# A change to a kernel

A Trainium2 kernel in raw Bass. Each change is traced through the code before it is run; then its result is given, and at the end why.

## The inputs

From the reference program:

~~~python
kernel_name = 'mk_gnn_ffn_d1_gnn_r32_88c1e4'
~~~

The reference program's inputs, by name, type and shape:

~~~text
x: float32 [3125, 256]
src: int32 [53125]
dst: int32 [53125]
L0_gnn_weight: float32 [256, 256]
L0_gnn_bias: float32 [256]
L0_ffn_U_i: float32 [256, 256]
L0_ffn_V_i: float32 [256, 256]
L0_ffn_b_i: float32 [256]
L0_ffn_U_f: float32 [256, 256]
L0_ffn_V_f: float32 [256, 256]
L0_ffn_b_f: float32 [256]
L0_ffn_U_c: float32 [256, 256]
L0_ffn_V_c: float32 [256, 256]
L0_ffn_b_c: float32 [256]
L0_ffn_U_o: float32 [256, 256]
L0_ffn_V_o: float32 [256, 256]
L0_ffn_b_o: float32 [256]
~~~

## The kernel

This version passes the check below. Parts that the changes do not touch are left out, as marked.

~~~python
from contextlib import ExitStack
import concourse.bass as bass
from concourse import mybir
F32 = mybir.dt.float32
I32 = mybir.dt.int32
U32 = mybir.dt.uint32
F16 = mybir.dt.float16
ALU = mybir.AluOpType
ACT = mybir.ActivationFunctionType
AX_X = mybir.AxisListType.X
P = 128
EPS = 1e-5
NODE_BLOCK = 125
RUN = 5
WINDOWS = 125
HOT_WINDOWS = 4
STEPS = 25
FIRST_GROUP = 2
HIDDEN = 24
# ... lines 20 to 25 stand in the diff
    H = U_i.shape[1]
    DH = D // P
    HH = H // P
    CHUNKS = N // STEPS
    NB = NODE_BLOCK
    BLOCKS = N // NB
# ... lines 32 to 47 left out
    X_CHUNK = 5
# ... lines 49 to 53 left out
    NORMS = [(0, 5), (5, 10), (10, 15), (15, 25)]
    B_LOW = 32
    CONSTS, LATER = 4, 6
    assert OUTS * HOT_WINDOWS == P and BLOCKS == NORMS[-1][1]
# ... lines 58 to 64 left out
    with ExitStack() as ctx:
        def sb(name, shape, dt=F32):
            return ctx.enter_context(nc.sbuf_tensor(name, shape, dt))
        def ps(name, shape, dt=F32):
            return ctx.enter_context(nc.psum_tensor(name, shape, dt))
        def sem(name):
            return ctx.enter_context(nc.semaphore(name))
# ... lines 72 to 84 left out
        dst_rows = early(EDGE_ROWS, EDGE_COLS, I32)
# ... lines 86 to 94 left out
        before = early(EDGE_ROWS, -(-ROW_PARTS * NW // 2), F16)[:, 0:ROW_PARTS * NW].rearrange("p (q w) -> p q w", q=ROW_PARTS)
        row_f = early(WIN_ROWS, WIN_BATCHES)
        row_i = early(WIN_ROWS, WIN_BATCHES, I32)
        in_row = early(WIN_ROWS, WIN_BATCHES)
        start_f = early(WIN_ROWS, WIN_BATCHES)
        start_i = early(WIN_ROWS, WIN_BATCHES, I32)
        win_edges = early(WIN_ROWS, WIN_BATCHES * WIN_EDGES * 2, I32).rearrange(
            "p (b e a) -> p b e a", b=WIN_BATCHES, a=2)
        row_thr = early(P, NW)
        win_rows = early(WIN_ROWS, WIN_BATCHES * ROW_LEN, I32).rearrange("p (b e) -> p b e", b=WIN_BATCHES)
# ... lines 105 to 116 left out
        LATE_KEYS = (3, 5)
        late_n = (LATE_KEYS[1] - LATE_KEYS[0]) * WIN_EDGES
        late_win = before_c[0:WIN_ROWS, 0:2 * late_n].bitcast(I32).rearrange("p (b e a) -> p b e a", a=2, e=WIN_EDGES)
# ... lines 120 to 129 left out
        g_dst = general(EDGE_COLS, I32)
        g_src = general(EDGE_COLS, I32)
# ... lines 132 to 134 left out
        g_src_now = general(2, I32)
# ... lines 136 to 145 left out
        iota = sb("iota", [P, P, 2], F16)
        covered = sb("covered", [P, 1])
        open_f = sb("open_f", [1, 1])
        open_i = sb("open_i", [1, 1], I32)
        ones = sb("ones", [P, 1])
# ... lines 151 to 154 left out
        minus_half = sb("minus_half", [P, 1])
# ... lines 156 to 162 left out
        w_exp = sb("w_exp", [P, 3], I32)
        w_scale = sb("w_scale", [P, 3])
        w_unscale = sb("w_unscale", [P, 3])
        w_half = sb("w_half", [P, 2])
        h16 = sb("h16", [P, 2, HH, CHUNKS], F16)
        gb = sb("gb", [P, 3, HH])
        gx_scale = sb("gx_scale", [P, 1])
        stats = sb("stats", [NB, BLOCKS, 6])
# ... lines 171 to 177 stand in the diff
        TB = 2
        z2T = sb("z2T", [P, 2, 2, DH, TB, NB], F16)
        n_half = COLS[0][1]
        gate = sb("gate", [P, 2, MT, n_half])
        ig = sb("ig", [P, 2, HH, n_half])
# ... lines 183 to 191 left out
        far_i = sb("far_i", [1, 1], I32)
        bank = [ps(f"bank{i}", [P, 512]) for i in range(8)]
        ps_count = [bank[2], bank[3], bank[4]]
        ps_sum = [bank[0], bank[1]]
        EARLY_SUMS = 8
        def sum_bank(turn):
            return bank[7] if turn == 0 else ps_sum[turn % 2]
        ps_zT = bank[5]
        ps_early = bank[7]
        ps_g = [bank[0], bank[1]]
        ps_x = [bank[2], bank[3]]
        ps_out = [bank[4], bank[6], bank[7]]
        ps_one = bank[5]
        KEY_ROUNDS = [(0, 1), (1, 3), LATE_KEYS]
        def edges_of(n):
            b0, b1 = KEY_ROUNDS[n]
            if KEY_ROUNDS[n] == LATE_KEYS:
# ... lines 209 to 217 left out
        def edges_at(a, b):
            slot = a if b == 0 else 2 * ((b - 1) % 2) + a
            return bank[7][:, slot * P:(slot + 1) * P]
# ... lines 221 to 229 left out
        table_set = sem("table_set")
# ... lines 231 to 244 left out
        keys_ready = sem("keys_ready")
# ... lines 246 to 254 left out
        w_hi = sem("w_hi")
        w_split = sem("w_split")
        b_hi = sem("b_hi")
        b_split = sem("b_split")
        uv_hi = sem("uv_hi")
# ... lines 260 to 266 stand in the diff
        stats_ready = sem("stats_ready")
        newton_seq = sem("newton_seq")
        aggregated = sem("aggregated")
        z_ready = sem("z_ready")
        zT_ps = sem("zT_ps")
        zT_hi = sem("zT_hi")
        zT_ready = sem("zT_ready")
        line_ps = sem("line_ps")
# ... lines 275 to 368 left out
        OUT_ALL = [(step, d) for step in range(STEPS) for d in range(HH)]
        PRODUCTS = [(0, 0), (1, 0), (0, 1)]
        SUM_AFTER = 4
        assert FULL == HIDDEN
        FINISH_AT, NORM_AT, TURN_AT, HIGH_AT, LOW_AT = 36, 55, 53, 54, 63
# ... lines 374 to 380 stand in the diff
            last = LAST_AT[place]
            if w in last:
                return BLOCKS - len(last) + last.index(w)
            if place != FINISH_AT:
                for b, later in enumerate(FIRST_LATER):
# ... lines 386 to 388 left out
            first = 0 if place == FINISH_AT else len(FIRST_LATER)
# ... lines 390 to 404 left out
        def gates_at(w, out=False):
            last = LAST_GATES_OUT if out else LAST_GATES
            def place(b, j1, u):
                if b in last:
                    return last[b][u]
                at = FIRST_GATES + FIRST_GATES_STEP * u if b == 0 else (j1 - 1) * BLOCKS + GATES_AT + GATES_STEP * u
                return at + (1 if out else 0)
            return [(b, (j0, j1), u) for b, (j0, j1) in enumerate(BATCHES) for u in range(UNITS)
                    if w == place(b, j1, u)]
# ... lines 414 to 416 left out
        LATE_O = bank[3]
# ... lines 418 to 449 left out
        def low_by_dve(t):
            return t >= BLOCKS - 4
        def lows_dve(t):
            return sum(low_by_dve(u) for u in range(t + 1))
        def lows_act(t):
# ... lines 455 to 461 stand in the diff
        assert len(HOTS_OF) == BLOCKS and sum(HOTS_OF) == OUTS
        def first_hots(j):
            return range(sum(HOTS_OF[:max(0, min(j, BLOCKS))]), sum(HOTS_OF[:max(0, min(j + 1, BLOCKS))]))
        def first_counts(j):
            return first_hots(j - HOTS_LATER)
# ... lines 467 to 471 left out
        def gates_bank(unit):
            return bank[4] if unit >= PAIRS * UNITS and unit < len(BATCHES) * UNITS and unit % 2 == 0 else bank[6]
# ... lines 474 to 497 left out
        def _(sp):
# ... lines 499 to 504 left out
            def load_x(c):
                js = slice(c * X_CHUNK, (c + 1) * X_CHUNK)
                for p0, p1 in SPLIT:
                    sp.dma_start(x_sb[p0:p1, js, :], x_steps[p0:p1, js, :]).then_inc(x_in[c], 16)
# ... lines 509 to 532 left out
            def store_out(t0, t1, done):
                for p0, p1 in SPLIT:
                    sp.dma_start(out_steps[p0:p1, t0:t1, :], x_sb[p0:p1, t0:t1, :]).then_inc(done, 16)
# ... lines 536 to 559 left out
        def _(pool):
            later = list(range(FIRST_GROUP, GROUPS_S))
            n_later = len(later)
            nc.gpsimd.iota(row_thr[:, 0:n_later * CHUNKS], pattern=[[RUN, n_later], [STEPS, CHUNKS]],
                           base=RUN * FIRST_GROUP, channel_multiplier=0,
                           allow_small_or_imprecise_dtypes=True).then_inc(iotas, 1)
            nc.gpsimd.iota(row_thr[:, n_later * CHUNKS:NW], pattern=[[RUN, GROUPS_S - n_later], [STEPS, CHUNKS]],
                           base=0, channel_multiplier=0, allow_small_or_imprecise_dtypes=True).then_inc(iotas, 1)
            nc.gpsimd.iota(col_thr[:, 0:n_later], pattern=[[RUN, n_later]], base=RUN * FIRST_GROUP,
                           channel_multiplier=STEPS, allow_small_or_imprecise_dtypes=True).then_inc(iotas, 1)
            nc.gpsimd.iota(col_thr[:, n_later:GROUPS_S], pattern=[[RUN, GROUPS_S - n_later]], base=0,
# ... lines 571 to 573 left out
            nc.gpsimd.memset(ones[:, :], 1.0).then_inc(consts, 1)
            nc.gpsimd.memset(ident[:, :], 0.0).then_inc(ident_zero, 1)
            pool.wait_ge(ident_zero, 1)
            nc.gpsimd.affine_select(out=ident[:, :], in_=ident[:, :], compare_op=ALU.not_equal, fill=1.0, base=0,
                                    pattern=[[-1, P]], channel_multiplier=1).then_inc(consts, 1)
# ... lines 579 to 584 stand in the diff
            nc.gpsimd.memset(edges_p[96:P, :], -1.0).then_inc(later_set, 1)
            pool.wait_ge(later_set, 1)
            nc.gpsimd.memset(ones16[:, :], 0.0).then_inc(ones_zero, 1)
            pool.wait_ge(ones_zero, 1)
            nc.gpsimd.memset(ones16[0:1, :], 1.0).then_inc(later_set, 1)
            nc.gpsimd.memset(ones16[B_LOW:B_LOW + 1, :], 1.0).then_inc(later_set, 1)
            pool.wait_ge(later_set, 3)
            nc.gpsimd.tensor_scalar(minus_one[:, :], ident[0:NB, 0:NB], -1.0, None, ALU.mult).then_inc(later_set, 1)
# ... lines 593 to 603 stand in the diff
                    to.rearrange("p e a -> p (e a)"), None, dst_src,
                    bass.IndirectOffsetOnAxis(ap=start_i[:, b:b + 1].bitcast(U32), axis=0),
                ).then_inc(win_edges_in[b], 16)
            nc.gpsimd.memset(counts[0][:, :, :, NB:P], 0.0).then_inc(later_set, 1)
            nc.gpsimd.memset(line[:, :, 2 * D:LINE], 1.0).then_inc(later_set, 1)
            pool.wait_ge(later_set, LATER)
            def first_norm(j):
                pool.wait_ge(rstd_ready, 1 + [j < j1 for j0, j1 in NORMS].index(True))
# ... lines 612 to 629 stand in the diff
                    roots[0] += 1
                    ins.then_inc(root_seq, 1)
                    pool.wait_ge(root_seq, roots[0])
                pool.wait_ge(variance_ready, turn + 1)
                link(nc.gpsimd.tensor_tensor(y, v, minus_half[0:NB, 0:1], ALU.pow))
                link(nc.gpsimd.tensor_scalar(t, y, v, y, ALU.mult, ALU.mult))
                link(nc.gpsimd.tensor_scalar(t, t, -0.5, 1.5, ALU.mult, ALU.add))
                nc.gpsimd.tensor_tensor(y, y, t, ALU.mult).then_inc(root_ready, 1)
            def early_old_part(t):
                if t == 1:
                    pool.wait_ge(e_start, 2)
                elif t >= SHARP:
                    pool.wait_ge(e_h, t - SHARP + 1)
# ... lines 643 to 653 stand in the diff
                    early_old_part(turn)
                root(turn, ORDER[turn])
            early_old_part(HIDDEN)
            def low_part(q, h, seen):
                c0, c1 = COLS[q]
# ... lines 659 to 662 left out
            def old_part(q, h, c):
                c0, c1 = COLS[q]
                nc.gpsimd.tensor_tensor(hc[:, q, :, 0:c1 - c0], h[:, :, c0:c1], c_st[:, c, :, c0:c1], ALU.mult
# ... lines 666 to 696 left out
            def run_round(done, starts):
# ... lines 698 to 704 left out
                low_part(0, h_start[:, :, :], done + starts)
                for r in range(RUN):
                    step(done + (starts + r), h_states[:, r - 1, :, :] if r else h_start[:, :, :],
                         h_states[:, r, :, :], r if r else C_START)
                with pool.Fori(1, GROUPS_S) as s:
                    for r in range(RUN):
                        step(s * RUN + (done + (starts + r)), h_step(s * RUN + (r - 1)), h_step(s * RUN + r), r)
            where_far(pool, general_blocks, run_round, None)
        @block.scalar
        def _(act):
            act.dma_start(w_sb[:, 0:DH * D].rearrange("p (d h) -> p d h", d=DH),
# ... lines 716 to 726 stand in the diff
                    act.wait_ge(zT_ps, j - 3)
                nc.scalar.activation(z[:, j % 4, :], x_sb[:, j, :], ACT.Identity, bias=shift[:, j:j + 1],
                                     scale=rstd[:, j:j + 1]).then_inc(z_ready, 1)
            def copy_keys(n):
                act.wait_ge(edges_ps, n + 1)
                for b in range(*KEY_ROUNDS[n]):
                    slot = 0 if b == 0 else 2 * ((b - 1) % 2)
                    nc.scalar.activation(
                        kp[:, b * OUTS:(b + 1) * OUTS, :, :].rearrange("p k a g -> p a k g"),
                        bank[7][:, slot * P:(slot + 2) * P].rearrange("p (a k g) -> p a k g", a=2, g=HOT_WINDOWS),
                        ACT.Copy).then_inc(keys_ready, 1)
            def line_high(t):
                act.wait_ge(line_ps, t + 1)
                nc.scalar.activation(line[:, t, D:2 * D], bank[t % 2][0:NB, 0:D], ACT.Copy).then_inc(line_hi, 1)
            def line_low(t):
                act.wait_ge(line_left, lows_act(t))
                nc.scalar.activation(line[:, t, 0:D], bank[t % 2][0:NB, 0:D], ACT.Copy).then_inc(line_low_act, 1)
# ... lines 744 to 754 left out
                n0, n = i - last, last + 1
                nc.scalar.activation(counts[g % 2][:, :, :, n0:n0 + n],
                                     ps_count[group % 3][0:NB, 0:n * KEYS].rearrange(
                                         "p (n r t) -> p r t n", n=n, r=RUN),
                                     ACT.Copy).then_inc(counted, 1)
# ... lines 760 to 780 stand in the diff
                    act.wait_ge(zT_ps, j + 1)
                    if j >= 3:
                        act.wait_ge(line_ps, j - 2)
                    nc.scalar.activation(zT[:, j % 3, 0, :, :],
                                         bank[5 + j % 2][:, 0:DH * NB].rearrange("p (d n) -> p d n", d=DH),
                                         ACT.Copy).then_inc(zT_hi, 1)
                if j in TURN_KEYS:
                    copy_keys(TURN_KEYS.index(j))
# ... lines 789 to 795 left out
            def gates_out(at, n):
                nonlocal tile
                if tile == 0:
                    act.wait_ge(gx_scales_ready, 4)
                    act.reg_load(gx_factor, gx_scale[0:1, 0:1].bitcast(I32))
# ... lines 801 to 823 left out
            def early_gate(t, m0, m1):
                act.wait_ge(e_ps, 2 * t - (1 if m0 == 0 else 0))
                if m0 > 0 and t >= SHARP:
                    act.wait_ge(e_h, t - SHARP + 1)
                nc.scalar.activation(gate_w[:, m0:m1, :],
                                     early_bank(t, m0)[:, 0:(m1 - m0) * CHUNKS].rearrange("p (m k) -> p m k", k=CHUNKS),
                                     ACT.Tanh, scale=gate_scale).then_inc(e_gate, 1)
# ... lines 831 to 837 stand in the diff
            for w in range(PLACES_END):
                if w + WINDOWS < NW:
                    counts_out(w + WINDOWS)
                if w == TURN_LATE_KEYS:
                    copy_keys(len(TURN_KEYS))
# ... lines 843 to 849 stand in the diff
                    n, u, w_from, w16 = uv_parts[UV_HIGH.index(w)]
                    nc.scalar.activation(w16[:, 0, :, n * H:(n + 1) * H], w_from[:, :, n, :], ACT.Copy,
                                         scale=uv_scale(n, u)).then_inc(uv_hi, 1)
                t = early_turn(w, E_SEED)
                if t:
# ... lines 855 to 868 left out
                for _, (j0, j1), u in gates_at(w, out=True):
                    gates_out(j0, j1 - j0)
# ... lines 871 to 890 left out
            def gate_ig(q, turn):
# ... lines 892 to 894 left out
                nc.scalar.activation(gate[:, q, 0:2 * HH, 0:n],
                                     ps_g[q][:, 0:2 * HH * n].rearrange("p (m k) -> p m k", k=n), ACT.Tanh,
                                     scale=gate_scale).then_inc(ig_gate[q], 1)
            def gate_o(q, turn):
# ... lines 899 to 901 left out
                nc.scalar.activation(gate[:, q, 2 * HH:MT, 0:n],
                                     ps_x[q][:, 0:HH * n].rearrange("p (m k) -> p m k", k=n), ACT.Tanh,
                                     scale=gate_scale).then_inc(o_gate[q], 1)
            def cell_tanh(q, turn, c, c0, c1):
                act.wait_ge(c_ready[q], turn)
                nc.scalar.activation(tc[:, q, :, 0:c1 - c0], c_st[:, c, :, c0:c1], ACT.Tanh,
# ... lines 908 to 945 left out
            def run_round(done, starts):
# ... lines 947 to 958 left out
                for q in range(2):
                    seed(q, first, done + 1)
                gates(0, 1, done + 1)
                for i in range(1, RUN * FIRST_GROUP):
                    turn = done + (1 + i)
# ... lines 964 to 967 left out
                with act.Fori(FIRST_GROUP, GROUPS_S) as s:
                    for r in range(RUN):
                        turn = s * RUN + (done + (1 + r))
                        seed(0, s * RUN + (r - RUN * FIRST_GROUP), turn)
                        gates(1, r, s * RUN + (done + r))
                        seed(1, s * RUN + (r - RUN * FIRST_GROUP), turn)
                        gates(0, (r + 1) % RUN, turn)
                gates(1, 0, done + STEPS)
            where_far(act, general_blocks, run_round, None)
        @block.tensor
        def _(pe):
            pe.wait_ge(col_set, 1)
            for k in range(ROW_PARTS):
                pe.wait_ge(before_ready, k + 1)
                for b in range(WIN_BATCHES):
                    mm = nc.tensor.matmul(bank[7][0:WIN_ROWS, b:b + 1], before[:, k, b * WIN_ROWS:(b + 1) * WIN_ROWS],
# ... lines 984 to 992 stand in the diff
                for n in range(n0, n1):
                    mm = nc.tensor.transpose(to[0:1, (n - n0) * P:(n - n0 + 1) * P], w_max[:, n:n + 1], ident[:, :])
                mm.then_inc(w_max_turned, 1)
            def spread_tops(n0, n1, to, times):
                pe.wait_ge(w_max_one, times)
                nc.tensor.matmul(to[:, 2 * P:2 * P + n1 - n0], ones_row[:, :], w_one[:, n0:n1], start=True, stop=True
# ... lines 999 to 1001 left out
            turn_tops(0, 1, bank[4], 1)
            keep_busy(WARM_TOPS)
            spread_tops(0, 1, bank[4], 1)
            keep_busy(WARM_FIRST)
            def turn_keys(n):
                b0, b1 = KEY_ROUNDS[n]
                pe.wait_ge(edges_placed, n + 1)
                if n:
                    pe.wait_ge(keys_ready, b0)
                if KEY_ROUNDS[n] == LATE_KEYS:
# ... lines 1012 to 1025 left out
                                 start=True, stop=True).then_inc(count_ps, 1)
            def sums(turn, s):
                of = counts[turn // RUN % 2][:, turn % RUN, s, :]
                nc.tensor.matmul(sum_bank(turn)[:, 0:D + 1], of, line[:, s, D:2 * D + 1],
                                 start=(s == 0), stop=False, skip_group_check=True)
                return nc.tensor.matmul(sum_bank(turn)[:, 0:D], of, line[:, s, 0:D],
# ... lines 1032 to 1043 stand in the diff
                    mm.then_inc(zT_ps, 1)
                for k in first_counts(j):
                    for w in range(windows_of(k), windows_of(k + 1)):
# ... lines 1047 to 1052 stand in the diff
                        pe.wait_ge(w_split, 1)
                        pe.wait_ge(b_split, 1)
                    if t >= 2 and low_by_dve(t - 2):
                        pe.wait_ge(line_low_dve, lows_dve(t - 2))
                    elif t >= 2:
                        pe.wait_ge(line_low_act, lows_act(t - 2))
                    nc.tensor.matmul(bank[t % 2][0:NB, 0:D], ones16[:, :], b16[:, :], start=True, stop=False)
                    parts = [(d, w_part, z_part) for w_part, z_part in PRODUCTS for d in range(DH)]
                    for n, (d, w_part, z_part) in enumerate(parts):
                        mm = nc.tensor.matmul(bank[t % 2][0:NB, 0:D], zT[:, t % 3, z_part, d, :],
                                              W16[:, w_part, d, :], start=False, stop=(n == len(parts) - 1))
                    mm.then_inc(line_ps, 1)
                t = j - 3
                if t >= 0 and not low_by_dve(t):
                    pe.wait_ge(line_hi, t + 1)
# ... lines 1068 to 1073 stand in the diff
                if j == BLOCKS + 2:
                    pe.wait_ge(counted, OUTS)
                    pe.wait_ge(keys_ready, KEY_ROUNDS[len(TURN_KEYS) - 1][1])
                    pe.wait_ge(later_set, LATER)
                    pe.wait_ge(line_low_act, lows_act(EARLY_SUMS - 1))
# ... lines 1079 to 1129 left out
            def early_product(to, m0, m1, v_part, h_part):
                for m in range(m0, m1):
                    for d in range(HH):
                        mm = nc.tensor.matmul(to[:, (m - m0) * CHUNKS:(m - m0 + 1) * CHUNKS],
# ... lines 1134 to 1139 left out
            def set_bits(have=()):
                for q, (c0, c1) in enumerate(COLS):
                    for to, m in ((ps_g[q], 2 * HH), (ps_x[q], HH)):
                        if any(to is b for b in have):
                            continue
                        mm = nc.tensor.matmul(to[:, 0:m * (c1 - c0)], V16[:, 0, 0, 0:P],
                                              V16[:, 0, 0, 0:m * (c1 - c0)], start=True, stop=True)
                mm.then_inc(bits_set, 1)
            for w in range(PLACES_END):
# ... lines 1149 to 1154 left out
                if w == TURN_LATE_KEYS:
                    turn_keys(len(TURN_KEYS))
                if w == 108:
                    pe.wait_ge(keys_ready, WIN_BATCHES)
# ... lines 1159 to 1176 left out
                for b, (j0, j1), u in gates_at(w):
                    gates_x(j1 - j0, b % 2, j1)
# ... lines 1179 to 1193 left out
                t = block_at(w, TURN_AT)
# ... lines 1195 to 1197 left out
            nc.tensor.matmul(ps_one[0:1, 0:1], covered[:, :], ones[:, 0:1], start=True, stop=True
                             ).then_inc(covered_ps, 1)
            def multiply(q, m0, m1, to, part, last):
# ... lines 1201 to 1203 left out
                for m in range(m0, m1):
                    for d in range(HH):
                        mm = nc.tensor.matmul(
                            to[:, m % (2 * HH) * n:(m % (2 * HH) + 1) * n], V16[:, v_part, d, m * P:(m + 1) * P],
# ... lines 1208 to 1238 left out
            for t in range(HIDDEN + 1, DONE + 1):
                n = t - HIDDEN
                for q in range(2):
                    full_products(q, n, n - 1, n)
                    for step, d in out_parts(t, q):
                        if (step, d) == (STEPS - 1, 1):
                            for a in range(NEAR_TESTS):
                                pe.wait_ge(near_ready, a + 1)
                                mm = nc.tensor.matmul(ps_one[0:1, 0:1], near[:, a:a + 1], ones[:, 0:1],
# ... lines 1248 to 1250 left out
            def general_block(j):
# ... lines 1252 to 1270 left out
                nc.tensor.matmul(ps_count[0][0:1, 0:1], covered[:, :], ones[:, 0:1], start=True, stop=True
# ... lines 1272 to 1280 left out
            def run_round(done, starts):
# ... lines 1282 to 1284 left out
                for r in range(RUN):
                    step(done + (starts + r), done + (1 + r))
                with pe.Fori(1, GROUPS_S) as s:
                    for r in range(RUN):
                        step(s * RUN + (done + (starts + r)), s * RUN + (done + (1 + r)))
# ... lines 1290 to 1294 left out
        def _(dve):
# ... lines 1296 to 1302 left out
            def link(ins):
                counted_op(ins)
                settle()
            def to_root(j0, j1):
                return nc.vector.tensor_scalar(var_eps[:, j0:j1], mv[:, j0:j1, 1], EPS, None, ALU.add)
            def rounded(t):
                link(nc.vector.tensor_scalar(t, t, ROUND, None, ALU.add))
                link(nc.vector.tensor_scalar(t, t, ROUND, None, ALU.subtract))
            def floor_of(to, t, n):
                link(nc.vector.tensor_scalar(to, t, 1.0 / n, -(n - 1) / (2.0 * n), ALU.mult, ALU.add))
                rounded(to)
            dve.wait_ge(iotas, 4)
            dve.wait_ge(dst_rows_in, 16 * len(SPLIT))
            link(nc.vector.tensor_copy(first_row, dst_rows[:, 0:EDGE_COLS:ROW_LEN]))
# ... lines 1317 to 1325 left out
            def chunk_stats(j0, j1):
                for j in range(j0, j1):
# ... lines 1328 to 1330 left out
            def chunk_to_root(n):
                j0, j1 = NORMS[n]
                for j in range(j0, j1):
                    dve.wait_ge(stats_ready, j + 1)
                    nc.vector.bn_aggr(mv[:, j, :], stats[:, j, :]).then_inc(aggregated, 1)
                dve.wait_ge(aggregated, j1)
                to_root(j0, j1).then_inc(var_ready, 1)
            def chunk_deviation(n):
                js = slice(*NORMS[n])
                ve, y, r = var_eps[:, js], rstd[:, js], newton[:, js]
                def done(ins):
                    nonlocal newtons
# ... lines 1343 to 1350 stand in the diff
                done(nc.vector.tensor_tensor(y, y, r, ALU.mult))
                nc.vector.scalar_tensor_tensor(out=shift[:, js], in0=mv[:, js, 0], scalar=-1.0, in1=y,
                                               op0=ALU.mult, op1=ALU.mult).then_inc(rstd_ready, 1)
            newtons = 0
            def top(n0, n1, of, times):
# ... lines 1356 to 1358 left out
            def scales(n0, n1, scale_to, of, times):
                dve.wait_ge(w_max_all, times)
                link(nc.vector.tensor_scalar(w_exp[:, n0:n1], of[:, 2 * P:2 * P + n1 - n0].bitcast(I32), 0x7F800000, None,
                                             ALU.bitwise_and))
                nc.vector.tensor_scalar(w_unscale[:, n0:n1].bitcast(I32), w_exp[:, n0:n1], -float(scale_to << 23), None,
                                        ALU.add).then_inc(unscales_ready, 1)
                nc.vector.tensor_scalar(w_scale[:, n0:n1].bitcast(I32), w_exp[:, n0:n1], -1.0,
                                        float((127 + 127 + scale_to) << 23), ALU.mult, ALU.add).then_inc(scales_ready, 1)
            def x_scales():
                dve.wait_ge(scales_ready, 2)
                dve.wait_ge(unscales_ready, 2)
                nc.vector.tensor_scalar(w_half[:, :], w_scale[:, 1:3], 0.5, None, ALU.mult).then_inc(scales_ready, 1)
                nc.vector.tensor_scalar(w_unscale[:, 2:3], w_unscale[:, 2:3], 0.5, None, ALU.mult
                                        ).then_inc(unscales_ready, 1)
                nc.vector.scalar_tensor_tensor(out=gx_scale[:, :], in0=w_unscale[:, 1:2], scalar=2.0,
                                               in1=w_scale[:, 2:3], op0=ALU.mult, op1=ALU.mult
                                               ).then_inc(gx_scales_ready, 1)
                for n in range(3):
                    nc.vector.tensor_scalar(gb[:, n, :], gb[:, n, :], w_scale[:, 2:3], 2.0 if n == 1 else 1.0,
                                            ALU.mult, ALU.mult).then_inc(gx_scales_ready, 1)
            def split_weights():
                dve.wait_ge(w_hi, 1)
                nc.vector.scalar_tensor_tensor(out=W16[:, 1, :, :],
                                               in0=w_sb[:, 0:DH * D].rearrange("p (d h) -> p d h", d=DH),
                                               scalar=w_scale[:, 0:1], in1=W16[:, 0, :, :], op0=ALU.mult,
# ... lines 1384 to 1386 left out
                nc.vector.scalar_tensor_tensor(out=b16[low, :], in0=w_sb[low, DH * D:(DH + 1) * D],
                                               scalar=w_scale[low, 0:1], in1=b16[low, :], op0=ALU.mult,
                                               op1=ALU.subtract).then_inc(b_split, 1)
            def window_starts(n):
                b0, b1 = KEY_ROUNDS[n]
                for b in range(b0, b1):
                    dve.wait_ge(win_rows_in[b], 16)
                    counted_op(nc.vector.scalar_tensor_tensor(
                        out=win_rows_f[:, b, :], in0=win_rows[:, b, :], scalar=col_thr[:, b:b + 1],
                        in1=ones[0:WIN_ROWS, 0:1].to_broadcast([WIN_ROWS, ROW_LEN]), op0=ALU.is_lt, op1=ALU.mult,
                        accum_out=in_row[:, b:b + 1]))
                settle()
                link(nc.vector.scalar_tensor_tensor(out=start_f[:, b0:b1], in0=row_f[:, b0:b1], scalar=float(ROW_LEN),
                                                    in1=in_row[:, b0:b1], op0=ALU.mult, op1=ALU.add))
                nc.vector.tensor_scalar(start_i[:, b0:b1], start_f[:, b0:b1], float(E - WIN_EDGES), None, ALU.min
                                        ).then_inc(starts_known, 1)
            def edge_places(n):
                b0, b1 = KEY_ROUNDS[n]
# ... lines 1405 to 1408 left out
                link(nc.vector.tensor_scalar(chunk, of_src, 1.0 / STEPS, -(STEPS - 1) / (2.0 * STEPS), ALU.mult, ALU.add))
                link(nc.vector.tensor_scalar(chunk, chunk, ROUND, None, ALU.add))
                link(nc.vector.tensor_scalar(chunk, chunk, ROUND, None, ALU.subtract))
# ... lines 1412 to 1416 left out
                nc.vector.scalar_tensor_tensor(out=key, in0=key, scalar=float(STEPS), in1=of_src,
                                               op0=ALU.mult, op1=ALU.add).then_inc(edges_placed, 1)
            def one_hots(k):
                if k % OUTS == 0:
                    dve.wait_ge(keys_ready, k // OUTS + 1)
# ... lines 1422 to 1425 left out
                nc.vector.tensor_tensor(hots[:, k % RING, :, :, 0:KEYS, :].rearrange("p a h n g -> p (a h) n g"),
                                        iota[:, 0:KEYS, :].unsqueeze(1).to_broadcast(of),
                                        pairs.unsqueeze(2).to_broadcast(of), ALU.is_equal).then_inc(hot_ready, 1)
            rows_ps = bank[7][0:WIN_ROWS, 0:WIN_BATCHES]
# ... lines 1430 to 1437 left out
            top(0, 1, bank[4], 1)
            chunk_stats(2, 3)
            scales(0, 1, 6, bank[4], 1)
# ... lines 1441 to 1446 left out
            def zT_low(t):
                dve.wait_ge(zT_hi, t + 1)
                nc.vector.tensor_tensor(zT[:, t % 3, 1, :, :],
                                        bank[5 + t % 2][:, 0:DH * NB].rearrange("p (d n) -> p d n", d=DH),
                                        zT[:, t % 3, 0, :, :], ALU.subtract).then_inc(zT_ready, 1)
            def line_low(t):
                dve.wait_ge(line_hi, t + 1)
                nc.vector.tensor_tensor(line[:, t, 0:D], bank[t % 2][0:NB, 0:D], line[:, t, D:2 * D],
# ... lines 1455 to 1494 left out
            def finish(j, turn):
# ... lines 1496 to 1499 left out
                link(nc.vector.tensor_scalar(inv[:, :], number, 1.0, w_scale[0:NB, 0:1], ALU.max, ALU.mult))
                link(nc.vector.reciprocal(inv[:, :], inv[:, :]))
                nc.vector.scalar_tensor_tensor(out=x_sb[:, j, :], in0=sum_bank(turn)[0:NB, 0:D], scalar=inv[:, 0:1],
                                               in1=x_sb[:, j, :], op0=ALU.mult, op1=ALU.add).then_inc(x1_ready, 1)
                dve.wait_ge(x1_ready, turn + 1)
# ... lines 1505 to 1511 stand in the diff
                nc.vector.tensor_scalar(z2[:, turn % 2, :], x_sb[:, j, :], mv[:, j, 0:1], rstd[:, j:j + 1],
                                        ALU.subtract, ALU.mult).then_inc(z2_ready, 1)
            def second_low(turn, buf, pos):
                dve.wait_ge(z2T_hi, turn + 1)
                nc.vector.tensor_tensor(z2T[:, buf, 1, :, pos, :],
                                        ps_zT[:, 0:DH * NB].rearrange("p (d n) -> p d n", d=DH),
                                        z2T[:, buf, 0, :, pos, :], ALU.subtract).then_inc(z2T_ready, 1)
            def count_covered():
                def key_test(to, value, op):
                    link(nc.vector.tensor_scalar(to.rearrange("p (k g) -> p k g", g=HOT_WINDOWS), kp[:, :, KEY, :],
                                                 value, None, op))
                key_test(inside, 0.0, ALU.is_ge)
                key_test(low_key, float(KEYS), ALU.is_lt)
                link(nc.vector.tensor_tensor(inside, inside, low_key, ALU.mult))
                nc.vector.tensor_reduce(covered[:, :], inside, AX_X, ALU.add).then_inc(covered_ready, 1)
# ... lines 1527 to 1533 left out
            def early_cell(t):
                dve.wait_ge(e_gate, 2 * t - 1)
                nc.vector.scalar_tensor_tensor(out=ig_w, in0=gate_w[:, 0:HH, :], scalar=1.0,
                                               in1=gate_w[:, HH:2 * HH, :], op0=ALU.add, op1=ALU.mult
# ... lines 1538 to 1540 left out
                of, to = early_cols(t)
                nc.vector.scalar_tensor_tensor(out=c_st[:, c_after(t), :, to], in0=hc_w[:, :, of], scalar=0.5,
                                               in1=ig_w[:, :, of], op0=ALU.mult, op1=ALU.add).then_inc(e_c, 1)
            def early_state(t):
                dve.wait_ge(e_tc, t)
                of, to = early_cols(t)
                state = nc.vector.scalar_tensor_tensor(out=h16[:, 0, :, to], in0=gate_w[:, 2 * HH:MT, of], scalar=1.0,
                                                       in1=tc_w[:, :, of], op0=ALU.add, op1=ALU.mult)
# ... lines 1549 to 1555 left out
            def early_exact(t):
                if t == HIDDEN:
                    dve.wait_ge(line_stored, 16)
                to = h_after(t) if t == HIDDEN else h_start[:, :, :]
                nc.vector.scalar_tensor_tensor(out=to, in0=gate_w[:, 2 * HH:MT, :], scalar=1.0, in1=tc_w,
                                               op0=ALU.add, op1=ALU.mult).then_inc(e_h, 1)
                if t + 1 < FULL:
                    return
# ... lines 1564 to 1570 stand in the diff
                    one_hots(group + HOTS_AHEAD)
                if w in weights_work:
                    weights_work[w]()
                b = block_at(w, FINISH_AT)
                if b is not None:
                    finish(ORDER[b], b)
                b = block_at(w, NORM_AT)
# ... lines 1578 to 1583 left out
                if w in UV_LOW:
                    n = UV_LOW[w]
                    m, u, w_from, w16 = uv_parts[n]
                    dve.wait_ge(uv_hi, n + 1)
                    nc.vector.scalar_tensor_tensor(out=w16[:, 1, :, m * H:(m + 1) * H], in0=w_from[:, :, m, :],
                                                   scalar=uv_scale(m, u),
                                                   in1=w16[:, 0, :, m * H:(m + 1) * H], op0=ALU.mult,
# ... lines 1591 to 1600 left out
            def new_part(q, turn):
# ... lines 1602 to 1604 left out
                nc.vector.scalar_tensor_tensor(out=ig[:, q, :, 0:n], in0=gate[:, q, 0:HH, 0:n], scalar=1.0,
                                               in1=gate[:, q, HH:2 * HH, 0:n], op0=ALU.add, op1=ALU.mult
                                               ).then_inc(ig_ready[q], 1)
            def cell(q, turn, c, c0, c1):
                dve.wait_ge(ig_ready[q], turn)
                nc.vector.scalar_tensor_tensor(out=c_st[:, c, :, c0:c1], in0=hc[:, q, :, 0:c1 - c0], scalar=0.5,
                                               in1=ig[:, q, :, 0:c1 - c0], op0=ALU.mult, op1=ALU.add
                                               ).then_inc(c_ready[q], 1)
            def state(q, to, n):
                return nc.vector.scalar_tensor_tensor(out=to, in0=gate[:, q, 2 * HH:MT, 0:n], scalar=1.0,
                                                      in1=tc[:, q, :, 0:n], op0=ALU.add, op1=ALU.mult)
# ... lines 1616 to 1653 left out
            def test_near(new, old, k0, k1, bound):
                a = near_tests[0]
                near_tests[0] += 1
                nc.vector.scalar_tensor_tensor(out=near_hits[:, a, :, 0:k1 - k0], in0=new[:, :, k0:k1], scalar=bound,
                                               in1=old[:, :, k0 + 1:k1 + 1], op0=ALU.add,
# ... lines 1659 to 1669 left out
            def add_out(step, d):
# ... lines 1671 to 1674 left out
                nc.vector.scalar_tensor_tensor(out=x_sb[:, step, cols], in0=ps_out[n % len(ps_out)][0:CHUNKS, 0:P],
                                               scalar=0.5, in1=x_sb[:, step, cols], op0=ALU.mult, op1=ALU.add
                                               ).then_inc(out_ready, 1)
            dve.wait_ge(sum_ps, BLOCKS)
            link(nc.vector.memset(h_start[:, :, 0:1], 0.0))
            for q in range(2):
                nc.vector.sem_inc(lo_ready[q], 1)
            for t in range(HIDDEN + 1, DONE + 1):
# ... lines 1683 to 1703 left out
                if n == 1:
                    dve.wait_ge(covered_ps, 1)
                    link(nc.vector.tensor_scalar(open_f[:, :], ps_one[0:1, 0:1], float(E), None, ALU.not_equal))
                    link(nc.vector.tensor_copy(open_i[:, :], open_f[:, :]))
# ... lines 1708 to 1713 left out
            nc.vector.tensor_scalar(far_i[:, :], ps_one[0:1, 0:1], float(P * 4 * HH * (CHUNKS - 1)), open_f[:, :],
# ... lines 1715 to 1717 left out
            def general_block(j):
                link(nc.vector.tensor_scalar(g_rel, g_key, -float(j * P), None, ALU.add))
                def one(e, b):
# ... lines 1721 to 1724 left out
                    nc.vector.tensor_scalar(g_hot[:, b, :], iota[0:EDGE_ROWS, :, 0], g_rel[:, bass.ds(e, 1)], None,
# ... lines 1726 to 1732 left out
            def general_blocks():
# ... lines 1734 to 1736 left out
                for of, row_length in ((g_src, NB), (g_dst, P)):
                    link(nc.vector.tensor_copy(g_rel, of))
                    floor_of(g_chunk, g_rel, STEPS)
                    link(nc.vector.scalar_tensor_tensor(out=g_rel, in0=g_chunk, scalar=-float(STEPS), in1=g_rel,
                                                        op0=ALU.mult, op1=ALU.add))
                    link(nc.vector.scalar_tensor_tensor(out=g_key, in0=g_rel, scalar=float(row_length), in1=g_chunk,
                                                        op0=ALU.mult, op1=ALU.add))
# ... lines 1744 to 1752 left out
            def run_round(done, starts):
                for q in range(2):
                    dve.wait_ge(h_ready[q], done + starts - 1)
                dve.wait_ge(lo_ready[0], done + starts - 1)
# ... lines 1757 to 1762 left out
                for q, (c0, c1) in enumerate(COLS):
                    dve.wait_ge(h_ready[q], done + starts)
                    nc.vector.tensor_scalar(h16[:, 0, :, c0:c1], h_start[:, :, c0:c1], 1.0, None, ALU.mult
# ... lines 1766 to 1775 left out
                for r in range(RUN):
                    for q in range(2):
                        step(q, done + (1 + r), h_states[:, r, :, :], (r + 1) % RUN)
                with dve.Fori(1, GROUPS_S) as s:
                    for r in range(RUN):
                        for q in range(2):
                            step(q, s * RUN + (done + (1 + r)), h_step(s * RUN + r), (r + 1) % RUN)
# ... lines 1783 to 1811 left out
~~~

## The check

Each version is built for the chip and then run in the instruction-level simulator with its race detector on. The run must end, and the outputs must be finite and agree with the reference within bounds. A version can fail by a data race, a semaphore race, a deadlock, NaN or inf, wrong values, a read of memory that it has not written, or a refusal by the build. The simulator fills memory that was never written with NaN and refuses most reads of bytes that still belong to an earlier tile. The race detector takes semaphore waits and drains, with what follows from them, as order. Queue order serves between TensorE's matmuls and transposes, except in the row-tile case below; on another engine it does not order a compute instruction's write after an earlier compute instruction's read, whatever the distance. It also counts as data races, when nothing orders them, two engines on one PSUM bank and 32-partition quadrant, reads included; two matmuls from different row tiles of one tiling mode into one bank and quadrant; and two Pool instructions in which different Q7 cores both read or both write the same 16 partitions, the cores being counted from each operand's start partition. A wait on an engine's compute instruction covers its earlier compute instructions. Most reads of SBUF or PSUM bytes last written under another tensor's name are refused, padding included.

## Change 1, to the kernel above

~~~diff
--- before.py
+++ after.py
@@ -20,6 +20,7 @@
 SHARP = 21
 FULL = 24
 STATE_TOL = 2.0 ** -18
+RSQRT_GUESS = 0x5F3759DF
 def kernel_body(nc, x, src, dst, dst_src, w_gnn, b_gnn, U_i, V_i, b_i, U_c, V_c, b_c, U_o, V_o, b_o, out):
     N, D = x.shape
     E = src.shape[0]
@@ -171,7 +172,6 @@
         mv = sb("mv", [NB, BLOCKS, 2])
         rstd = sb("rstd", [NB, BLOCKS])
         var_eps = sb("var_eps", [NB, BLOCKS])
-        sd = sb("sd", [NB, BLOCKS])
         newton = sb("newton", [NB, BLOCKS])
         shift = sb("shift", [NB, BLOCKS])
         z2 = sb("z2", [NB, 2, D])
@@ -260,7 +260,8 @@
         uv_split = sem("uv_split")
         rstd_ready = sem("rstd_ready")
         var_ready = sem("var_ready")
-        sqrt_ready = sem("sqrt_ready")
+        power_ready = sem("power_ready")
+        half_set = sem("half_set")
         variance_ready = sem("variance_ready")
         root_seq = sem("root_seq")
         root_ready = sem("root_ready")
@@ -374,7 +375,7 @@
         GATES_AT, GATES_STEP = 62, 8
         FIRST_LATER = (12, 11, 8)
         FIRST_GATES, FIRST_GATES_STEP, FIRST_TURN_LATER = 99, 4, 3
-        LAST_AT = {FINISH_AT: (561, 580, 605, 630), NORM_AT: (575, 587, 622, 632), TURN_AT: (576, 588, 625, 632),
+        LAST_AT = {FINISH_AT: (561, 580, 605, 630), NORM_AT: (575, 587, 622, 632), TURN_AT: (576, 588, 625, 635),
                    HIGH_AT: (577, 588, 625, 637), LOW_AT: (579, 589, 626, 634)}
         PLACES_END = 650
         def block_at(w, place):
@@ -455,7 +456,8 @@
             return t + 1 - lows_dve(t)
         PLACE_KEYS, TURN_KEYS = (4, 8), (5, 11)
         HOTS_FROM, HOTS_LATER = 6, 3
-        WARM_TOPS, WARM_FIRST, WARM_EACH = 8, 21, 1
+        WARM_TOPS, WARM_FIRST, WARM_EACH, WARM_KEYS = 8, 21, 1, 8
+        WARM_TURN, WARM_LINE = {14: 5, 15: 7}, {6: 3, 12: 4, 14: 3}
         HOTS_AHEAD = 3
         FIRST_HOTS = OUTS + HOTS_AHEAD
         HOTS_OF = [0] * HOTS_FROM + [2, 2, 1, 2, 1, 1, 1] + [2] * 11 + [0]
@@ -579,6 +581,13 @@
             nc.gpsimd.iota(iota[:, :, :], pattern=[[1, P], [0, 2]], base=0, channel_multiplier=0,
                            allow_small_or_imprecise_dtypes=True).then_inc(consts, 1)
             nc.gpsimd.memset(ones_row[:, :], 1.0).then_inc(consts, 1)
+            nc.gpsimd.memset(minus_half[:, :], -0.5).then_inc(half_set, 1)
+            pool.wait_ge(half_set, 1)
+            def first_power(n):
+                j0, j1 = NORMS[n]
+                pool.wait_ge(var_ready, n + 1)
+                nc.gpsimd.tensor_tensor(rstd[:, j0:j1], var_eps[:, j0:j1], minus_half[0:NB, 0:1].to_broadcast([NB, j1 - j0]),
+                                        ALU.pow).then_inc(power_ready, 1)
             pool.wait_ge(consts, 4)
             pool.wait_ge(before_ready, ROW_PARTS)
             nc.gpsimd.memset(late_edges[96:P, :], -1.0).then_inc(late_pads, 1)
@@ -593,11 +602,15 @@
             pool.wait_ge(later_set, 4)
             pool.wait_ge(rows_known, 1)
             for b in range(WIN_BATCHES):
+                if b == 2:
+                    first_power(0)
                 pool.indirect_dma_start(
                     win_rows[:, b, :], None, dst.rearrange("(r c) -> r c", c=ROW_LEN),
                     bass.IndirectOffsetOnAxis(ap=row_i[:, b:b + 1].bitcast(U32), axis=0),
                 ).then_inc(win_rows_in[b], 16)
             for b in range(WIN_BATCHES):
+                if b == 1:
+                    first_power(1)
                 pool.wait_ge(starts_known, 1 + [b < b1 for b0, b1 in KEY_ROUNDS].index(True))
                 to = win_edges[:, b, :, :] if b < LATE_KEYS[0] else late_win[:, b - LATE_KEYS[0], :, :]
                 pool.indirect_dma_start(
@@ -612,18 +625,19 @@
                 pool.wait_ge(zT_ps, j - 3)
                 nc.gpsimd.tensor_scalar(z[:, j % 4, :], x_sb[:, j, :], rstd[:, j:j + 1], shift[:, j:j + 1],
                                         ALU.mult, ALU.add).then_inc(z_pool, 1)
+            first_power(2)
             for j in range(BLOCKS):
+                if j == NORMS[3][0]:
+                    first_power(3)
                 if z_by_pool(j):
                     first_norm(j)
-            nc.gpsimd.memset(minus_half[:, :], -0.5).then_inc(root_seq, 1)
             nc.gpsimd.memset(h16[:, 0, :, :], 0.0).then_inc(e_start, 1)
             pool.wait_ge(edges_ps, len(TURN_KEYS))
             for b in range(*LATE_KEYS):
                 pool.wait_ge(win_edges_in[b], 16)
             pool.wait_ge(line_ps, BLOCKS)
             nc.gpsimd.memset(counts[1][:, :, :, NB:P], 0.0).then_inc(pads_set, 1)
-            roots = [1]
-            pool.wait_ge(root_seq, 1)
+            roots = [0]
             def root(turn, j):
                 y, t, v = rstd[:, j:j + 1], newton[:, j:j + 1], var_eps[:, j:j + 1]
                 def link(ins):
@@ -643,11 +657,11 @@
                 else:
                     pool.wait_ge(e_hi, t - 1)
                 nc.gpsimd.tensor_tensor(hc_w, h_start[:, :, :] if t >= SHARP else h16[:, 0, :, :], c_st[:, c_before(t), :, :], ALU.mult).then_inc(e_hc, 1)
-            for turn in range(BLOCKS):
+            for turn in range(BLOCKS - 1):
                 if turn == 3:
                     pool.wait_ge(edges_ps, len(KEY_ROUNDS))
                     nc.gpsimd.memset(c_st[:, :, :, :], 0.0).then_inc(e_start, 1)
-                if 3 <= turn < BLOCKS - 1:
+                if turn >= 3:
                     early_old_part(turn - 2)
                 if turn == BLOCKS - 2:
                     early_old_part(turn - 1)
@@ -716,11 +730,6 @@
                           w_gnn.rearrange("(a p) h -> p a h", p=P)).then_inc(w_in, 16)
             with nc.allow_non_contiguous_dma("bias to every partition"):
                 act.dma_start(w_sb[:, DH * D:(DH + 1) * D], b_gnn.partition_broadcast(P)).then_inc(w_in, 16)
-            def deviation(n):
-                j0, j1 = NORMS[n]
-                act.wait_ge(table_set, 1)
-                act.wait_ge(var_ready, n + 1)
-                nc.scalar.activation(sd[:, j0:j1], var_eps[:, j0:j1], ACT.Sqrt).then_inc(sqrt_ready, 1)
             def first_norm(j):
                 act.wait_ge(rstd_ready, 1 + [j < j1 for j0, j1 in NORMS].index(True))
                 if j >= 4:
@@ -760,21 +769,14 @@
             gate_scale = act.alloc_register("gate_scale")
             gx_factor = act.alloc_register("gx_factor")
             act.wait_ge(consts, 1)
-            nc.scalar.activation(sd[0:1, 0:1], ones[0:1, 0:1], ACT.Sqrt).then_inc(table_set, 1)
+            nc.scalar.activation(tc[0:1, 0, 0, 0:1], ones[0:1, 0:1], ACT.Tanh).then_inc(table_set, 1)
             act.wait_ge(scales_ready, 1)
             nc.scalar.activation(W16[:, 0, :, :], w_sb[:, 0:DH * D].rearrange("p (d h) -> p d h", d=DH), ACT.Copy,
                                  scale=w_scale[:, 0:1]).then_inc(w_hi, 1)
             nc.scalar.activation(b16[:, :], w_sb[0:B_LOW + 1, DH * D:(DH + 1) * D], ACT.Copy,
                                  scale=w_scale[0:B_LOW + 1, 0:1]).then_inc(b_hi, 1)
-            deviation(0)
             first_norm(0)
             for j in range(BLOCKS + 3):
-                if j == 3:
-                    deviation(1)
-                if j == 7:
-                    deviation(2)
-                if j == 13:
-                    deviation(3)
                 if j + 1 < BLOCKS and not z_by_pool(j + 1):
                     first_norm(j + 1)
                 if j < BLOCKS:
@@ -831,7 +833,7 @@
             def early_tanh(t):
                 of, to = early_cols(t)
                 if t == 1:
-                    act.wait_ge(table_set, 2)
+                    act.wait_ge(table_set, 1)
                 act.wait_ge(e_c, t)
                 nc.scalar.activation(tc_w[:, :, of], c_st[:, c_after(t), :, to], ACT.Tanh, scale=0.5).then_inc(e_tc, 1)
             UV_HIGH = (56, 62, 68, 74, 80, 86)
@@ -843,7 +845,6 @@
                 if w == 97:
                     act.wait_ge(unscales_ready, 3)
                     act.reg_load(gate_scale, w_unscale[0:1, 2:3].bitcast(I32))
-                    nc.scalar.activation(tc[0:1, 0, 0, 0:1], ones[0:1, 0:1], ACT.Tanh).then_inc(table_set, 1)
                 if w in UV_HIGH:
                     if w == UV_HIGH[0]:
                         act.wait_ge(scales_ready, 3)
@@ -984,9 +985,9 @@
                                           ones_col[0:EDGE_ROWS, 0:1], start=(k + b == 0), stop=(k == ROW_PARTS - 1),
                                           skip_group_check=True)
             mm.then_inc(before_ps, 1)
-            def keep_busy(n):
+            def keep_busy(n, to=bank[3][:, 0:2 * P]):
                 for _ in range(n):
-                    nc.tensor.matmul(bank[3][:, 0:2 * P], iota[:, :, 0], iota[:, :, :].rearrange("p n g -> p (n g)"),
+                    nc.tensor.matmul(to, iota[:, :, 0], iota[:, :, :].rearrange("p n g -> p (n g)"),
                                      start=True, stop=True)
             def turn_tops(n0, n1, to, times):
                 pe.wait_ge(w_max_ready, times)
@@ -1032,12 +1033,13 @@
                                         start=False, stop=(s == BLOCKS - 1), skip_group_check=True)
             for j in range(BLOCKS + 3):
                 if j < BLOCKS:
+                    if j >= 2:
+                        pe.wait_ge(zT_ready, j - 1)
+                    keep_busy(WARM_TURN.get(j, 0), bank[5 + j % 2][:, 2 * P:4 * P])
                     if z_by_pool(j):
                         pe.wait_ge(z_pool, zs_pool(j))
                     else:
                         pe.wait_ge(z_ready, j + 1 - zs_pool(j))
-                    if j >= 2:
-                        pe.wait_ge(zT_ready, j - 1)
                     for d in range(DH):
                         mm = nc.tensor.transpose(bank[5 + j % 2][:, d * NB:(d + 1) * NB],
                                                  z[:, j % 4, d * P:(d + 1) * P], ident[0:NB, 0:NB])
@@ -1047,6 +1049,7 @@
                         count(w)
                 t = j - 2
                 if 0 <= t < BLOCKS:
+                    keep_busy(WARM_LINE.get(j, 0), bank[5 + j % 2][:, 2 * P:4 * P])
                     pe.wait_ge(zT_ready, t + 1)
                     if t == 0:
                         pe.wait_ge(later_set, 4)
@@ -1068,6 +1071,8 @@
                     nc.tensor.matmul(bank[t % 2][0:NB, 0:D], minus_one[:, :], line[:, t, D:2 * D], start=False,
                                      stop=True, skip_group_check=True).then_inc(line_left, 1)
                 if j in TURN_KEYS:
+                    if j == TURN_KEYS[0]:
+                        keep_busy(WARM_KEYS)
                     turn_keys(TURN_KEYS.index(j))
                 if j < HOTS_FROM + HOTS_LATER:
                     keep_busy(WARM_EACH)
@@ -1343,8 +1348,7 @@
                     newtons += 1
                     ins.then_inc(newton_seq, 1)
                     dve.wait_ge(newton_seq, newtons)
-                dve.wait_ge(sqrt_ready, n + 1)
-                done(nc.vector.reciprocal(y, sd[:, js]))
+                dve.wait_ge(power_ready, n + 1)
                 done(nc.vector.tensor_tensor(r, y, y, ALU.mult))
                 done(nc.vector.tensor_tensor(r, r, ve, ALU.mult))
                 done(nc.vector.tensor_scalar(r, r, -0.5, 1.5, ALU.mult, ALU.add))
@@ -1505,7 +1509,20 @@
                 link(nc.vector.bn_stats(stats[:, j, :], x_sb[:, j, :]))
                 link(nc.vector.bn_aggr(mv[:, j, :], stats[:, j, :]))
                 to_root(j, j + 1).then_inc(variance_ready, 1)
+            def last_root(j):
+                y, t, v = rstd[:, j:j + 1], newton[:, j:j + 1], var_eps[:, j:j + 1]
+                dve.wait_ge(variance_ready, BLOCKS)
+                link(nc.vector.tensor_scalar(y.bitcast(I32), v.bitcast(I32), -0.5, float(RSQRT_GUESS), ALU.mult, ALU.add))
+                for three in (3.0, 12.0):
+                    link(nc.vector.tensor_scalar(t, y, v, y, ALU.mult, ALU.mult))
+                    link(nc.vector.tensor_scalar(y, t, -three, y, ALU.add, ALU.mult))
+                link(nc.vector.tensor_scalar(t, y, v, y, ALU.mult, ALU.mult))
+                link(nc.vector.tensor_scalar(t, t, -0.5 / 4096.0, 1.5 / 16.0, ALU.mult, ALU.add))
+                dve.wait_ge(root_ready, BLOCKS - 1)
+                nc.vector.tensor_tensor(y, y, t, ALU.mult).then_inc(root_ready, 1)
             def second_norm(j, turn):
+                if turn == BLOCKS - 1:
+                    last_root(j)
                 dve.wait_ge(root_ready, turn + 1)
                 if turn >= 2:
                     dve.wait_ge(z2T_ps, turn - 1)
@@ -1564,7 +1581,7 @@
                 dve.wait_ge(e_hi, t)
                 dve.wait_ge(e_h, t - SHARP + 2)
                 nc.vector.tensor_tensor(h16[:, 1, :, :], to, h16[:, 0, :, :], ALU.subtract).then_inc(e_lo, 1)
-            UV_LOW = {69: 0, 74: 1, 79: 2, 128: 3, 152: 4, 165: 5}
+            UV_LOW = {64: 0, 71: 1, 77: 2, 128: 3, 152: 4, 165: 5}
             for w in range(PLACES_END):
                 group, pos, _ = out_group(w + WINDOWS)
                 if pos == 0 and group + HOTS_AHEAD < GROUPS:
~~~

### Trace

1. The diff, hunk by hunk.
 - Adds the constant `RSQRT_GUESS`.
 - Drops buffer `sd`.
 - Swaps semaphore `sqrt_ready` for `power_ready` and `half_set`.
 - Moves the last TURN_AT place from 632 to 635.
 - Adds `WARM_KEYS`, `WARM_TURN` and `WARM_LINE`.
 - Pool: `minus_half` is set early, and `first_power(n)` writes `rstd` by pow.
 - Pool: `first_power(0)` and `(1)` sit in the indirect DMA loops, `(2)` and `(3)` around the block loop.
 - Pool: the late memset goes, `roots = [0]`, and the root loop runs 24 turns.
 - ACT: `deviation` goes, the first table use becomes Tanh into `tc`, and `table_set` is awaited at 1.
 - PE: `keep_busy` gains a target, the `zT_ready` wait moves ahead of the z wait, and three warming sites appear, two of them on bank 5 or 6.
 - DVE: `power_ready` replaces sqrt and reciprocal, `last_root` is new, and `UV_LOW` places move.

2. `minus_half` and `first_power`. Pool writes all 128 partitions of `minus_half`, increments `half_set`, and waits for 1. The Trainium skill's GPSIMD page says consecutive Pool instructions are no barrier between cores; here a semaphore stands between. The pow reads `var_eps[:, j0:j1]` after `var_ready >= n+1`, whose increment sits on DVE's `to_root`. It writes `rstd[:, j0:j1]`, and DVE waits `power_ready >= n+1` before its Newton step. For n=0 the columns are 0..4; for n=3 they are 15..24. All operands are in SBUF with 125 partitions and start at 0. No uninitialised byte is read.

3. Can the new Pool waits lock up? `first_power(0)` holds back `win_rows` DMA b=2 until `var_ready` is 1; `first_power(1)` holds `win_edges` b=1 until 2. DVE's order between `chunk_to_root`, `window_starts` and `edge_places` is largely in left-out lines (1441 to 1446 and 1455 to 1494), so that cycle cannot be shown or excluded there. For `first_power(3)`, Pool comes to j=15 after its own blocks below 15, which wait at most `zT_ps >= 11`; the printed lines show no cycle.

4. `root_seq`. The memset formerly took increment 1, with `roots = [1]`. Now `roots = [0]` and the first link waits for 1, so the counts agree. Pool does turns 0..23, giving `root_ready` 24. DVE's `last_root` waits `variance_ready >= 25`, then `root_ready >= 24` before the final write, whose increment makes 25. Thus the two engines' increments of `root_ready` are ordered. The Pool loop calls `early_old_part(turn-2)` for turns 3..23, plus 22 and 23 at turn 23, then 24: the same set as before.

5. Arithmetic of `last_root`. The guess is the integer RSQRT constant minus half the bits. The ALU is fp32, so low bits round, which only perturbs a guess. With t=y²v, y(t-3) gives -2y1; then t is 4t1 and y1'(4t1-12) gives 16y2; then t is 256t2. The last factor is -256t2/8192 + 1.5/16, and times 16 that is y2(1.5-0.5t2). This is a correct third Newton step. `newton` and `rstd` columns belong to block j, which Pool no longer touches in the root loop. No wrong value arises.

6. ACT. The Tanh writes one element of `tc` from `ones` after `consts >= 1`; `table_set` reaches 1 and the later wait asks for 1. The removed `deviation` carried only waits for `var_ready` and `table_set`; `first_norm` still waits on `rstd_ready`, which follows the pow.

7. PE at the turn site. For j=14, `zT_ready >= 13` is awaited first, then five matmuls write `bank[5][:, 256:512]`. Block 12 used bank 5. `zT_low(12)` is the 13th `zT_ready` increment and itself waits `zT_hi >= 13`, so both readers of block 12 have finished. j=15 likewise uses bank 6 after `zT_low(13)`. The transposes take columns 0:250, so the bytes are apart too. This site closes through the moved wait.

8. PE at the line site: does the same bank still have a reader? `WARM_LINE` has j=6. Instructions in order are: transposes of block 6 into `bank[5 + 6 % 2]` = bank 5, columns 0:250, the last with `mm.then_inc(zT_ps, 1)`, making 7; then `first_counts(6)` = `first_hots(3)`, where `HOTS_OF[0:6]` is all zero, so the range is empty; then t=4 and `keep_busy(3, bank[5][:, 2 * P:4 * P])`; only then `pe.wait_ge(zT_ready, 5)`. No PE wait lies between the increment to 7 and the three writes.

9. The other side. ACT at j=6 waits `zT_ps >= 7` and `line_ps >= 4`, then reads `bank[5][:, 0:250]` into `zT`. `line_ps` 4 is the line product of t=3, issued by PE at j=5, before the new matmuls. `zT_ps` 7 is also earlier than them. A wait covers an instruction and earlier ones, not later ones. So ACT's read may start while PE writes columns 256:512 of bank 5, on all four quadrants. ACT's earlier printed `first_norm(7)` wait, `zT_ps >= 4` at most, adds nothing. DVE's `zT_low(6)` waits on ACT's `zT_hi`, and reads bank 5 in the same unordered span.

10. Do disjoint columns save it? The Trainium skill's PSUM page says TensorE write against ScalarE or VectorE access in one bank and quadrant collides even at disjoint columns. The check counts it as a data race. Could PE be held until ACT is done? The next PE wait, `zT_ready >= 5`, stands after the writes and concerns block 4 only.

11. The other `WARM_LINE` places. At j=14 the pattern recurs on bank 5 with block 14, and at j=12 with block 12. Counts may sit between, but j=6 has none. `WARM_KEYS` writes bank 3 at j=5, before the first counts at j=9, so no count reader is in flight. `UV_LOW` place 64 still waits `uv_hi >= 1`.

12. Weighing. The unordered pair at j=6, PE's warming write against ACT's read of bank 5, follows from fully printed lines. The only competing risk is a Pool/DVE lock in left-out DVE lines, for which nothing printed speaks. A PSUM bank data race is the expected first failure.

Verdict before the run: it fails with a data race (chance of passing: 5 in 100).

### Result

The version failed with a data race.

~~~text
PsumBankConflict: PSUM bank conflict (core 0): Activation READ(bank5) and the earlier PE WRITE(bank5) both use PSUM bank 5, partitions 0-31, and nothing orders them: the earlier instruction is PE instruction #120 and engine Activation is only synchronized with PE instructions through #117.
Prior Instruction I-5795 :  PE Matmult out=[dt.float32@bank5_set+256:[[512, 128], [1, 256]]] in=[dt.float16@iota_set:[[256, 128], [1, 256]], dt.float16@iota_set:[[256, 128], [2, 128]]] start_tensor_calc=True stop_tensor_calc=True tile_size=(128, 128) tile_position=(0, 0) 
Current Instruction I-3009 : ACT Activation wait:S[line_ps]>=4 out=[dt.float16@gx_set+2048:[[38500, 128], [1, 250]]] in=[dt.float32@bank5_set:[[512, 128], [1, 250]], 0, 1, 0] func=ActivationFunctionType.Copy  update:S[zT_hi]++1
~~~

## Trying a fix

Steps 8 and 9 found it: PE #120 is the `WARM_LINE` write into bank 5, and ACT, waiting `line_ps` >= 4, is ordered only through #117. The line's own `bank[t % 2]` is free once the wait for block t - 2 precedes warming; j = 12 and 14 are mended too.

~~~diff
--- before.py
+++ after.py
@@ -1050,5 +1050,9 @@
                 t = j - 2
                 if 0 <= t < BLOCKS:
-                    keep_busy(WARM_LINE.get(j, 0), bank[5 + j % 2][:, 2 * P:4 * P])
+                    if t >= 2 and low_by_dve(t - 2):
+                        pe.wait_ge(line_low_dve, lows_dve(t - 2))
+                    elif t >= 2:
+                        pe.wait_ge(line_low_act, lows_act(t - 2))
+                    keep_busy(WARM_LINE.get(j, 0), bank[t % 2][:, 2 * P:4 * P])
                     pe.wait_ge(zT_ready, t + 1)
                     if t == 0:
@@ -1056,8 +1060,4 @@
                         pe.wait_ge(w_split, 1)
                         pe.wait_ge(b_split, 1)
-                    if t >= 2 and low_by_dve(t - 2):
-                        pe.wait_ge(line_low_dve, lows_dve(t - 2))
-                    elif t >= 2:
-                        pe.wait_ge(line_low_act, lows_act(t - 2))
                     nc.tensor.matmul(bank[t % 2][0:NB, 0:D], ones16[:, :], b16[:, :], start=True, stop=False)
                     parts = [(d, w_part, z_part) for w_part, z_part in PRODUCTS for d in range(DH)]
~~~

At j = 6, 12 and 14 the target is bank 0, whose readers of block t - 2 end before the moved wait passes. The line product then restarts the bank. PE issues nothing between the old and new wait places, so no cycle arises; the correction matmul of t - 2 was issued one iteration earlier. The remaining risk is a later fault, in `last_root` or the final places, which the first message hid. Chance of passing: 84 in 100.

The patched version passed the check.

The run confirms that warming in `bank[t % 2]`, behind the moved wait, is accepted; it was not run on a chip. The patch cures the fault. It gives up warming during the wait for block t - 2's low copy. "PE issues nothing between the old and new wait places" is false: the `keep_busy` matmuls stand there, but they increment no semaphore. No run tested j = 12 or 14 alone.

## Why change 1 failed

Deciding rule, from the check and the Trainium skill's PSUM page: two engines must be kept apart by bank and quadrant, not by columns. Before the change the early warming used bank 3, and the next transposes into bank 5 or 6 stood behind a `zT_ready` wait. The page measures such overlaps as collisions on trn2, so a chip is exposed whenever the two overlap; this kernel was not run there.

The trace in hindsight. The verdict's expectation of a data race was right. Steps 8 to 10 decided it, and the message confirms the ACT read. Step 3 rested on left-out DVE lines for the Pool waits; the patched version's pass shows no lock there in the simulator, since the patch leaves those waits as they were. Step 11 extended the pattern to j=12 and j=14; the patch moves these too, but no message names them and counts that may stand between are partly left out, so they stay likely. The `zT_low(6)` overlap in step 9 stays likely: PE waits for no such read before the writes, but most of DVE's loop is left out and the message names ACT alone. Step 12 speaks of "fully printed lines", yet ACT's lines 789 to 795 are left out; a wait there before j=6 could have ordered the read, and the message shows that none did.

To carry over. When dummy matmuls are added to a PSUM bank whose result was just signalled to another engine, check that they are ordered with that bank's readers in the same quadrants: either PE waits for the readers before the dummies, or the readers wait for the dummies. Spare columns of the bank do not separate them.
